# A change to a kernel

A Trainium2 kernel in raw Bass. Each change is traced through the code before it is run; then its result is given, and at the end why.

## The inputs

From the reference program:

~~~python
kernel_name = 'mk_gps_d2_gnn_r8_309ef2'
~~~

The reference program's inputs, by name, type and shape:

~~~text
x: float32 [1250, 1024]
src: int32 [20000]
dst: int32 [20000]
edge_type_2: int32 [20000]
L0_gnn_W: float32 [1024, 1024]
L0_gnn_b: float32 [1024]
L0_mix_W_qkv: float32 [1024, 3072]
L0_mix_gamma: float32 [1024]
L0_mix_beta: float32 [1024]
L0_mix_W_out: float32 [1024, 1024]
L0_mix_b_out: float32 [1024]
L0_ffn_w_gate: int32 [384, 1024]
L0_ffn_w_up: int32 [384, 1024]
L0_ffn_w_down: int32 [1024, 384]
L1_gnn_ln_weight: float32 [1024]
L1_gnn_W_rel: float32 [2, 1024, 286]
L1_gnn_W_root: float32 [1024, 286]
L1_gnn_conv_bias: float32 [286]
L1_gnn_wo_weight: float32 [286, 1024]
L1_mix_w_qkv: float32 [3072, 1024]
L1_mix_w_out: float32 [1024, 1024]
L1_mix_b_out: float32 [1024]
L1_ffn_Wg: float32 [1024, 8]
L1_ffn_W1: float32 [8, 1024, 256]
L1_ffn_b1: float32 [8, 256]
L1_ffn_W2: float32 [8, 256, 1024]
L1_ffn_b2: float32 [8, 1024]
~~~

## The kernel

This version passes the check below. Parts that the changes do not touch are left out, as marked.

~~~python
from contextlib import ExitStack
import numpy as np
import concourse.bass as bass
from concourse import mybir
F32 = mybir.dt.float32
F16 = mybir.dt.float16
I16 = mybir.dt.int16
I32 = mybir.dt.int32
U32 = mybir.dt.uint32
ALU = mybir.AluOpType
ACT = mybir.ActivationFunctionType
AX = mybir.AxisListType
NODES, DIM, EDGES = 1250, 1024, 20000
TN, NT = 128, 10
NP = TN * NT
LAST = NODES - TN * (NT - 1)
KD = DIM // 128
# ... lines 18 to 24 left out
NE, HE = 8, 256
# ... lines 26 to 36 left out
SLOTS = [("mix0_qkv", 3 * PAIRS // 2), ("gnn0", 4), ("mix0_out", 4), ("ffn_up", 3), ("ffn_down", 1),
         ("gnn1", 3), ("gnn1_out", 1), ("mix1_qkv", PAIRS), ("mix1_out", 4), ("moe", 2 * NE)]
ATT = 6 + 6 * NT
TILES = [("mix0", PAIRS * ATT + PAIRS // 2 * NT), ("gnn0", 4 * NT), ("mix0_out", 4 * NT), ("agg0", 2 * NT), ("ffn_up", 18),
         ("ffn_down", 2 * NT), ("gnn1", 5 * NT), ("gnn1_out", 2 * NT), ("mix1", PAIRS * 18),
         ("mix1_out", 4 * NT), ("gate", 30), ("moe", 26 * NE - 6)]
# ... lines 43 to 55 left out
        self.eng, self.sem, self.base, self.local, self.reg, self.per = eng, sem, 0, 0, None, 0
# ... lines 57 to 71 left out
def build_program(nc, A, out):
    with ExitStack() as ctx:
        def region(name, size):
            t = ctx.enter_context(nc.sbuf_tensor(name, [128, size // 2], F16))
            def view(off, dt, *shape, parts=128):
                n = int(np.prod(shape)) * (4 if dt in (F32, I32, U32) else 2)
# ... lines 78 to 87 left out
        def sb(name, shape, dt):
            return ctx.enter_context(nc.sbuf_tensor(name, shape, dt))
        def sem(name):
            return ctx.enter_context(nc.semaphore(name))
# ... lines 92 to 95 left out
        WR = region("WR", 12288 + 4 * 6144)
# ... lines 97 to 102 left out
        wst, wsti = WR(0, F32, 3072), WR(0, I32, 3072)
        wh = [WR(12288 + 12288 * s, F16, 3072) for s in range(2)]
# ... lines 105 to 115 left out
        ei = SR(S1 + 18432, I32, 3, ET, parts=EP)
        blki = SR(S1 + 18432 + 1920 + 1920, I32, ET, parts=EP)
# ... lines 118 to 125 left out
        smalli = SR(S1 + 28816, I32, NB, parts=EP)
# ... lines 127 to 159 left out
        XMh, XMl = R2(0, F16, KD, NP), R2(20480, F16, KD, NP)
# ... lines 161 to 163 left out
        b1t = SR(S1, F32, 2, NE)
# ... lines 165 to 167 left out
        wg_f = SR(S1 + 8768, F32, KD, NE)
        wg_h, wg_l = SR(S1 + 9024, F16, KD, NE), SR(S1 + 9152, F16, KD, NE)
        gs = [SR(S1 + 9280 + 320 * j, F32, NT, NE, parts=TN) for j in range(8)]
        g1 = [SR(S1 + 11840 + 40 * j, F32, NT, parts=TN) for j in range(4)]
        gid = SR(S1 + 12000, F32, NE, parts=TN)
        gsx = SR(S1 + 12032, F16, NT, SROWS, parts=TN)
        ident_h = SR(S1 + 13952, F16, 128)
        ident = sb("ident", [128, 128], F32)
        fold = sb("fold", [128, DH], F32)
        stats = sb("stats", [TN, 2, 2, 6], F32)
        mv = sb("mv", [TN, NT, 2], F32)
        rstd = sb("rstd", [TN, NT], F32)
        veps = sb("veps", [TN, NT], F32)
        halves = sb("halves", [TN, NT], F32)
        negm = sb("negm", [TN, NT], F32)
        units = sb("units", [128, 4], F32)
        tick = sb("tick", [TN, 2], F32)
        b1s = sb("b1s", [128, 2, 2], F32)
        nbias = sb("nbias", [TN, NT], F32)
        ssq = sb("ssq", [TN, NT], F32)
        rn = sb("rn", [TN, 2, NT], F32)
        deg = sb("deg", [TN, 3, NT], F32)
        st_ids = sb("st_ids", [1, NST], F32)
        st_off = sb("st_off", [1, NST], F32)
        st_offi = sb("st_offi", [1, NST], I32)
        lnw = sb("lnw", [128, KD], F32)
        dens = sb("dens", [TN, 4], F32)
        kvs = sb("kvs", [128, 2, 130], F32)
        ps = ctx.enter_context(nc.psum_tensor("ps", [128, 4, 512], F32))
        pt = ctx.enter_context(nc.psum_tensor("pt", [128, 2, 2, 512], F32))
        pb = [ps[:, 0:3, :].rearrange("p a b -> p (a b)"),
              pt[:, :, :, :].rearrange("p a b c -> p (a b c)")]
        edges_d = nc.dram_tensor("edges_sorted", (NST * ST, 2), F32, kind="Internal").ap()
        g0_d = nc.dram_tensor("g0_split", (TN, 2, NT, DIM), F16, kind="Internal").ap()
        bc_d = nc.dram_tensor("counts", (TN, NB, NP), I16, kind="Internal").ap()
        const_ready = sem("const_ready")
        w_loaded = sem("w_loaded")
        w_float = sem("w_float")
        w_split = sem("w_split")
        slot_begun = sem("slot_begun")
        mm_done = sem("mm_done")
        evac = sem("evac")
        hi_done = sem("hi_done")
        mv_ready = sem("mv_ready")
        st_ready = sem("st_ready")
        deg_ready, dis_ready, ms_ready, ms_root = sem("deg_ready"), sem("dis_ready"), sem("ms_ready"), sem("ms_root")
        z_normed, z_gained = sem("z_normed"), sem("z_gained")
        gb_loaded, g_hi, g_back = sem("gb_loaded"), sem("g_hi"), sem("g_back")
        g_saved = [sem(f"g_saved{r}") for r in range(4)]
        bc_clear = sem("bc_clear")
        z_ready = sem("z_ready")
        turn_done = sem("turn_done")
        turn_hi = sem("turn_hi")
        turn_lo = sem("turn_lo")
        dve_chain, act_chain, pool_chain = sem("dve_chain"), sem("act_chain"), sem("pool_chain")
        e_loaded = sem("e_loaded")
        e_total = sem("e_total")
        e_sums = sem("e_sums")
        e_pos = sem("e_pos")
        e_clear = sem("e_clear")
        e_moved = sem("e_moved")
        e_back = sem("e_back")
        shuffled = sem("shuffled")
        p_used = sem("p_used")
        acc_out = sem("acc_out")
        fold_done, fold_out = sem("fold_done"), sem("fold_out")
        b_loaded = sem("b_loaded")
        xr_loaded = [sem(f"xr_loaded{i}") for i in range(NT)]
        x_biased = sem("x_biased")
        g_ready = sem("g_ready")
        oh_ready = sem("oh_ready")
        oh_used = sem("oh_used")
        bc_saved = sem("bc_saved")
        t_ready = sem("t_ready")
        at_hi, at_lo = sem("at_hi"), sem("at_lo")
        sg_ready = sem("sg_ready")
        h_hi, h_done = sem("h_hi"), sem("h_done")
        zx_added = sem("zx_added")
        sq_done = sem("sq_done")
        c_loaded = [sem("c_loaded0"), sem("c_loaded1")]
        c_hi, c_lo = sem("c_hi"), sem("c_lo")
        rows_out = sem("rows_out")
        b_free = sem("b_free")
        lnw_loaded, iota_ready, l_loaded, rn_ready, y_min = sem("lnw_loaded"), sem("iota_ready"), sem("l_loaded"), sem("rn_ready"), sem("y_min")
        y_exp = sem("y_exp")
        y_done = sem("y_done")
        e_min, e_exp, e_relu, k_done = sem("e_min"), sem("e_exp"), sem("e_relu"), sem("k_done")
        kv_done, kv_out, o_done = sem("kv_done"), sem("kv_out"), sem("o_done")
        gate_w, gate_split, g_exp, g_mask, scores_ready = (sem("gate_w"), sem("gate_split"), sem("g_exp"),
                                                           sem("g_mask"), sem("scores_ready"))
# ... lines 258 to 263 stand in the diff
                eng.wait_ge(w_split, n)
            eng.dma_start(dst, src).then_inc(w_loaded, 16)
        def rows_of(i):
            return TN if i < NT - 1 else LAST
        def one(ap):
            return ap.rearrange("a p n -> p (a n)")
        def turn_view(s, blocks=KD, parts=128, width=TN):
            if blocks <= 4:
                return pt[0:parts, s, 0, 0:blocks * width].rearrange("p (k n) -> p k n", n=width)
            return pt[0:parts, s, :, 0:4 * width].rearrange("p b (k n) -> p b k n", n=width)
        def nodes_of(t, i):
            return t[:, :, bass.ds(i * TN, TN)].rearrange("p (b k) n -> p b k n", b=2)
        def row(t, i):
            return t[:, bass.ds(i, 1)].rearrange("p a n -> p (a n)")
        def piped(make, copy, eng, chain=None, per=0):
            make(0, 0)
            with eng.Fori(0, NT // 2 - 1) as j:
                if chain:
                    chain.enter(j, per)
                for s in range(2):
                    make(j * 2 + (s + 1), 1 - s)
                    copy(j * 2 + s, s)
            if chain:
                chain.leave(NT // 2 - 1)
            make(NT - 1, 1)
            copy(NT - 2, 0)
            copy(NT - 1, 1)
        NORM0 = {"ln0": 0, "lnO": NT, "ln1": 2 * NT, "ln2": 3 * NT, "ln3": 4 * NT}
        def norm_stats(ch, i, tile):
            s = i % 2
            nc.vector.bn_stats(stats[:, s, 0], tile[:, 0:512])
            ch.link(nc.vector.bn_stats(stats[:, s, 1], tile[:, 512:1024]))
            ch.add(nc.vector.tensor_copy(tick[:, 1:2], tick[:, 0:1]))
            nc.vector.bn_aggr(mv[:, i], stats[:, s].rearrange("p a b -> p (a b)")).then_inc(mv_ready, 1)
        def norm_scale(pool, ch, stage, i):
            pool.wait_ge(mv_ready, NORM0[stage] + i + 1)
            at = slice(i, i + 1)
            ch.add(nc.gpsimd.tensor_tensor(negm[:, at], mv[:, i, 0:1], units[0:TN, 0:1], ALU.mult))
            ch.link(nc.gpsimd.tensor_tensor(veps[:, at], mv[:, i, 1:2], units[0:TN, 1:2], ALU.add))
            ch.link(nc.gpsimd.tensor_tensor(rstd[:, at], veps[:, at], halves[:, 0:1], ALU.pow))
            nc.gpsimd.tensor_tensor(nbias[:, at], negm[:, at], rstd[:, at], ALU.mult).then_inc(st_ready, 1)
        def turn_lows(dve, stage, i, s, hi, lo, scale):
            dve.wait_ge(turn_hi, i + (H0[stage] + 1))
            nc.vector.scalar_tensor_tensor(nodes_of(lo, i), turn_view(s), scale, nodes_of(hi, i),
                                           ALU.mult, ALU.subtract).then_inc(turn_lo, 1)
        def norm_dve(dve, ch, stage, hi, lo, scale, src=X):
            for i in range(NT + 1):
                if i < NT:
                    norm_stats(ch, i, src[:, i])
                if i >= 1:
                    turn_lows(dve, stage, i - 1, (i - 1) % 2, hi, lo, scale)
        def norm_one(act, stage, i, src=X, signal=None, to=z):
            act.wait_ge(st_ready, NORM0[stage] + i + 1)
            nc.scalar.activation(to[i % 2][:, 0:DIM], src[:, i], ACT.Identity, bias=nbias[:, i:i + 1],
                                 scale=rstd[:, i:i + 1]).then_inc(signal or z_ready, 1)
        def copy_one(act, stage, i, hi, scale):
            act.wait_ge(turn_done, TURN0[stage] + i + 1)
            nc.scalar.activation(nodes_of(hi, i), turn_view(i % 2), ACT.Copy, scale=scale).then_inc(turn_hi, 1)
        def norm_act(act, stage, hi, scale, src=X):
            for i in range(NT):
                if i >= 2:
                    copy_one(act, stage, i - 2, hi, scale)
                norm_one(act, stage, i, src)
            for i in (NT - 2, NT - 1):
                copy_one(act, stage, i, hi, scale)
        def turn8(s, src=None):
            for k in range(KD):
                t = nc.tensor.transpose(pt[:, s, k // 4, k % 4 * TN:(k % 4 + 1) * TN],
                                        (z[s] if src is None else src)[:, k * 128:(k + 1) * 128], ident[0:TN, 0:TN])
            t.then_inc(turn_done, 1)
        def wait_ring(pe, T):
            if not isinstance(T, int) or T >= 4:
                pe.wait_ge(evac, T - 3)
        def three(o, terms):
            n, first = len(terms), None
            for k, (ah, al, bh, bl) in enumerate(terms):
                m = nc.tensor.matmul(o, ah, bh, start=(k == 0), stop=False)
                first = first or m
                nc.tensor.matmul(o, ah, bl, start=False, stop=False)
                m = nc.tensor.matmul(o, al, bh, start=False, stop=(k == n - 1))
            return first, m
        def gemm_nodes(pe, n, T, b, s, xh, xl, nk, width, chunks, kparts=None, tiles=range(NT)):
            pe.wait_ge(w_split, n + 1)
            kp = kparts or [128] * nk
            Wh, Wl = (w[s][:, 0:nk * width * chunks].rearrange("p (k n) -> p k n", k=nk) for w in (wh, wl))
            for i in tiles:
                for c in range(chunks):
# ... lines 351 to 353 left out
                    x, m = three(ps[0:TN, (b + t) % 4, 0:width],
# ... lines 355 to 358 left out
                    m.then_inc(mm_done, 1)
        def unit(pe, n, t, o, xh, xl, i):
            pe.wait_ge(w_split, n + 1)
            Wh, Wl = (w[n % 2][:, 0:2048].rearrange("p (k n) -> p k n", k=KD) for w in (wh, wl))
# ... lines 363 to 366 left out
            m.then_inc(mm_done, 1)
        def g_unit(pe, u):
            T = TILE0["gnn0"] + u
            wait_ring(pe, T)
            unit(pe, SLOT0["gnn0"] + u // NT, u, ps[0:TN, T % 4, 0:256], XTh, XTl, u % NT)
        def out_bank(u):
            return ps[0:TN, 3, 0:256] if u % 2 == 0 else pt[0:TN, 1, 1, 0:256]
        def gemm_features(pe, T, b, Wh, Wl, xh, xl, begin=False):
            for c, (off, w) in enumerate(CH):
                wait_ring(pe, T + c)
                x, m = three(ps[:, (b + c) % 4, 0:w],
# ... lines 378 to 380 left out
                m.then_inc(mm_done, 1)
# ... lines 382 to 386 left out
        def add_to_x(dve, T, b, i, cols, scale):
            dve.wait_ge(mm_done, T + 1)
            x = X[:, i, cols]
            nc.vector.scalar_tensor_tensor(x, ps[0:TN, b % 4, 0:x.shape[1]], scale, x,
# ... lines 391 to 399 left out
        def v0_pe_one(pe, d, T, i):
            n = SLOT0["mix0_qkv"] + 3 * d
            pe.wait_ge(w_split, n + 1)
            W = [w[n % 2][:, 0:2048].rearrange("p (k n) -> p k n", k=KD) for w in (wh, wl)]
            wait_ring(pe, T + i)
            at = slice(i * TN, (i + 1) * TN)
            a, b = three(ps[0:TN, (T + i) % 4, 0:256], [(XTh[:, k, at], XTl[:, k, at], W[0][:, k], W[1][:, k])
# ... lines 407 to 409 left out
            b.then_inc(mm_done, 1)
# ... lines 411 to 413 left out
        def v0_act_one(act, d, T, i):
            act.wait_ge(mm_done, T + i + 1)
            nc.scalar.activation(Vst[d % 2][:, i, :, 0:DH],
                                 ps[0:TN, (T + i) % 4, 0:256].rearrange("p (h d) -> p h d", h=4), ACT.Copy,
# ... lines 418 to 423 left out
        def v0_dve_one(dve, d, T, i):
            dve.wait_ge(hi_done, T + i + 1)
            nc.vector.scalar_tensor_tensor(
                Vst[d % 2][:, i, :, DH:128], ps[0:TN, (T + i) % 4, 0:256].rearrange("p (h d) -> p h d", h=4),
# ... lines 428 to 431 left out
        def qk0_pe(pe, p, T):
            n = SLOT0["mix0_qkv"] + 3 * (p // 2) + 1 + p % 2
            pe.wait_ge(w_split, n + 1)
            W = [w[n % 2][:, 0:2048].rearrange("p (k j n) -> p k j n", k=KD, j=2) for w in (wh, wl)]
            for j in range(2):
                for c, (off, w) in enumerate(CH):
                    t = 3 * j + c
                    wait_ring(pe, T + t)
                    a, b = three(ps[:, (T + t) % 4, 0:w], [(W[0][:, k, j], W[1][:, k, j], XTh[:, k, off:off + w],
# ... lines 441 to 443 left out
                    b.then_inc(mm_done, 1)
        def qk0_act(act, p, T):
            for j in range(2):
                for c, (off, w) in enumerate(CH):
                    t = 3 * j + c
                    act.wait_ge(mm_done, T + (t + 1))
                    if t == 0 and p > 0:
                        act.wait_ge(shuffled, p * SHUF)
                    nc.scalar.activation(scr[2 * j][:, off:off + w], ps[:, (T + t) % 4, 0:w], ACT.Copy,
                                         scale=QS / (XS * WS)).then_inc(hi_done, 1)
        def qk0_dve_one(dve, T, t):
# ... lines 455 to 457 left out
            nc.vector.scalar_tensor_tensor(scr[2 * j + 1][:, off:off + w], ps[:, (T + t) % 4, 0:w],
# ... lines 459 to 477 left out
        def attn_pe(pe, p, T, s):
            units = [(g, kb) for g in range(6) for kb in range(NT)]
            V, v0 = values_of(p)
            def score(u):
# ... lines 482 to 486 left out
                o, keys = ps[0:r, (T + u) % 4, 0:w], Kst[s][h][:, kb * TN:kb * TN + r]
                nc.tensor.matmul(o, keys, Qst[s][h][0][:, off:off + w], start=True, stop=False)
                nc.tensor.matmul(o, keys, Qst[s][h][1][:, off:off + w],
                                 start=False, stop=True).then_inc(mm_done, 1)
# ... lines 491 to 520 left out
        def attn_act(act, p, T, s):
            for u in range(60):
# ... lines 523 to 525 left out
                act.wait_ge(mm_done, T + (u + 1))
# ... lines 527 to 529 left out
                nc.scalar.activation(Ph[u % 4][0:r, 0:w], ps[0:r, (T + u) % 4, 0:w], ACT.Relu
# ... lines 531 to 545 left out
        def fold_act(act, p, h):
            act.wait_ge(fold_done, p * 2 + (h + 1))
            nc.scalar.activation(
                O0[:, :, bass.ds(p * 128 + h * DH, DH)].rearrange("p (a b) d -> p a b d", a=2),
                pt[0:TN, 1, :, 0:5 * DH].rearrange("p a (b d) -> p a b d", d=DH), ACT.Copy).then_inc(fold_out, 1)
        def attn_dve(dve, p, T, s):
            for u in range(6 * NT):
                w, r = CH[GROUPS[u // NT][1]][1], rows_of(u % NT)
                dve.wait_ge(hi_done, T + (u + 1))
                nc.vector.scalar_tensor_tensor(Pl[u % 4][0:r, 0:w], ps[0:r, (T + u) % 4, 0:w], 0.0, Ph[u % 4][0:r, 0:w],
# ... lines 556 to 584 left out
        MT1 = TILE0["moe"]
        def experts(eng, up, down):
            with eng.Fori(0, NE // 2 - 1) as j:
                for s in range(2):
                    up(eng, j * 2 + (s + 1), j * 52 + (MT1 + 26 * s), 1 - s, MT1 + 26 * s)
                    down(eng, j * 2 + s, j * 52 + (MT1 + 26 * s + 6), s, MT1 + 26 * s + 6)
            e, T = NE - 2, MT1 + 26 * (NE - 2)
# ... lines 592 to 596 left out
        def moe_up_pe(pe, e, T, s, b=None):
# ... lines 598 to 600 left out
            W = [w[par][:, 0:2048].rearrange("p (k n) -> p k n", k=KD) for w in (wh, wl)]
            for h in range(2):
                cols = slice(h * 128, (h + 1) * 128)
                gemm_features(pe, T + 3 * h, b + 3 * h, lambda k: W[0][:, k, cols], lambda k: W[1][:, k, cols],
                              XMh, XMl, begin=(h == 0))
        def moe_down_pe(pe, e, T, s, b):
            pe.wait_ge(m_done, e * 6 + 6)
            lastone = isinstance(e, int) and e == NE - 1
            n = e * 2 + (SLOT0["moe"] + 2) if not lastone else SLOT0["moe"] + 2 * NE - 1
# ... lines 610 to 620 left out
        def _(pe):
# ... lines 622 to 675 left out
            def gather(i, c):
# ... lines 677 to 680 left out
                _, m = three(ps[0:TN, T % 4, :],
                             [(ATh[s][:, k], ATl[s][:, k], G0[:, 0, k, c * 512:(c + 1) * 512],
                               G0[:, 1, k, c * 512:(c + 1) * 512]) for k in range(NT)])
                m.then_inc(mm_done, 1)
# ... lines 685 to 689 left out
            def ffn_up(u, h):
# ... lines 691 to 694 left out
                V = [half[n % 2][:, 0:2048].rearrange("p (k j n) -> p k j n", k=KD, j=2) for half in (wh, wl)]
                wait_ring(pe, t)
                pe.wait_ge(turn_lo, r1 + min(4 * c + 4, NT))
                x, m = three(ps[:, t % 4, 0:w], [(V[0][:, k, h], V[1][:, k, h], XTh[:, k, off:off + w],
# ... lines 699 to 701 left out
                m.then_inc(mm_done, 1)
# ... lines 703 to 745 left out
            with pe.Fori(0, NT // 2) as q:
                for r in range(NREL):
                    pe.wait_ge(c_lo, q * 2 + (r + 1))
                    for l in range(2):
# ... lines 750 to 752 left out
                        _, m = three(ps[0:TN, (T0 + t) % 4, 0:FFP],
                                     [(Bh[r][:, k, at], Bl[r][:, k, at], Hh[r][:, k], Hl[r][:, k])
                                      for k in range(NT)])
                        m.then_inc(mm_done, 1)
# ... lines 757 to 767 left out
            T0 = TILE0["mix1"]
            def qkv1(p, T, b, s):
                pe.wait_ge(w_split, p + (SLOT0["mix1_qkv"] + 1))
                W = [w[s].rearrange("p (k n) -> p k n", k=KD) for w in (wh, wl)]
                gemm_features(pe, T, b, lambda k: W[0][:, k, 0:128], lambda k: W[1][:, k, 0:128],
                              XTh, XTl, begin=True)
                for i in range(NT):
                    wait_ring(pe, T + (3 + i))
                    at = slice(i * TN, (i + 1) * TN)
                    _, m = three(ps[0:TN, (b + 3 + i) % 4, 0:256],
                                 [(XTh[:, k, at], XTl[:, k, at], W[0][:, k, 128:384], W[1][:, k, 128:384])
                                  for k in range(KD)])
                    m.then_inc(mm_done, 1)
            def attend1(p, T, b, s):
                pe.wait_ge(k_done, p * 13 + 13)
                for i in range(NT):
                    m = nc.tensor.matmul(pt[:, 0, s, 0:129], kf[s][0:rows_of(i), i], vf[s][0:rows_of(i), i], start=(i == 0),
                                         stop=(i == NT - 1))
                m.then_inc(kv_done, 1)
                pe.wait_ge(kv_out, p + 1)
                for a in range(5):
                    wait_ring(pe, T + a)
                    for l in range(2):
                        i = 2 * a + l
                        m = nc.tensor.matmul(ps[0:TN, (b + a) % 4, l * 130:(l + 1) * 130],
                                             qf[s][:, i * TN:(i + 1) * TN], kvs[:, s], start=True, stop=True)
                    m.then_inc(mm_done, 1)
            pairs1(pe, qkv1, attend1)
            T0 = TILE0["mix1_out"]
            n0, r0, r3 = SLOT0["mix1_out"], TURN0["tO"], TURN0["ln3"]
            def turnO(i):
                pe.wait_ge(turn_lo, r0 + i - 1)
                turn8(i % 2, O1[:, i])
            def out1(c, i):
                gemm_nodes(pe, n0 + c, T0 + NT * c, T0 + NT * c, c % 2, XTh, XTl, KD, 256, 1, tiles=[i])
            def turn3(i):
                pe.wait_ge(z_ready, Z0["ln3"] + i + 1)
                pe.wait_ge(turn_lo, r3 + i - 1)
                turn8(i % 2)
            pe.wait_ge(evac, T0)
            for i in range(3):
                turnO(i)
            for i in range(NT):
                if i + 3 < NT:
                    turnO(i + 3)
                pe.wait_ge(turn_lo, r0 + i + 1)
                out1(0, i)
            for c in (1, 2):
                for i in range(NT):
                    out1(c, i)
            for i in range(NT):
                out1(3, i)
                if i >= 3:
                    turn3(i - 3)
            T = TILE0["gate"]
            pe.wait_ge(gate_split, 1)
            wait_ring(pe, T)
            for i in range(NT):
                if 5 <= i < 8:
                    turn3(i + 2)
                pe.wait_ge(turn_lo, r3 + i + 1)
                at = slice(i * TN, (i + 1) * TN)
                _, m = three(ps[0:TN, T % 4, i * NE:(i + 1) * NE],
                             [(XMh[:, k, at], XMl[:, k, at], wg_h[:, k], wg_l[:, k]) for k in range(KD)])
            m.then_inc(mm_done, 1)
            moe_up_pe(pe, 0, MT0, 0)
            pe.wait_ge(scores_ready, 1)
            for a in range(3):
                t = TILE0["gate"] + 7 + a
                wait_ring(pe, t)
                for l in range(4 if a < 2 else 2):
                    m = nc.tensor.matmul(ps[0:SROWS, t % 4, l * TN:(l + 1) * TN], gsx[:, 4 * a + l],
                                         ident_h, start=True, stop=True)
                m.then_inc(mm_done, 1)
            pe.wait_ge(evac, TILE0["gate"] + 10)
            pe.wait_ge(b2_split, 1)
            for i in range(NT):
                for c in range(2):
                    t = TILE0["gate"] + 10 + 2 * i + c
                    wait_ring(pe, t)
# ... lines 848 to 853 stand in the diff
            for i in range(2):
                norm_one(act, "ln0", i)
            for i in range(NT + 3):
                if i < NT:
                    copy_one(act, "ln0", i, XTh, XS)
                    if i + 2 < NT:
                        norm_one(act, "ln0", i + 2)
                if i >= 3:
                    v0_act_one(act, 0, T0, i - 3)
            qk0_act(act, 0, T0 + NT)
            mix0(act, v0_act, qk0_act, attn_act)
            r0 = TURN0["lnO"]
            def norm(i):
                norm_one(act, "lnO", i, O0, z_normed)
            def g_high(u):
                act.wait_ge(evac, TILE0["gnn0"] + u + 1)
                if u >= 4:
                    act.wait_ge(g_saved[u % 4], 16 * (u // 4))
                nc.scalar.activation(gstage[u % 4][:, 0], gtmp[u % 2], ACT.Copy, scale=GS).then_inc(g_hi, 1)
            for i in range(2):
                norm(i)
            for i in range(NT):
                for u in range(4 * i, 4 * i + 4):
                    g_high(u)
                act.wait_ge(turn_done, r0 + i + 1)
                nc.scalar.activation(nodes_of(OT0h, i), turn_view(i % 2), ACT.Copy, scale=OS0).then_inc(turn_hi, 1)
                if i + 2 < NT:
                    norm(i + 2)
            for r in range(4):
                act.wait_ge(g_saved[r], 16 * NT)
            for st in range(NST):
                act.wait_ge(oh_used, st * 4 + 4)
                if st >= 2:
                    act.wait_ge(b_free, st - 1)
                nc.scalar.activation(rw[st % 2], pb[st % 2][0:TN, 0:BW], ACT.Copy).then_inc(rows_out, 1)
            T0, r0 = TILE0["agg0"], TURN0["agg0"]
            with act.Fori(0, NT // 2) as j:
                for s in range(2):
                    i = j * 2 + s
                    act.wait_ge(t_ready, i + 1)
                    act.wait_ge(mm_done, i * 2 + (T0 - 2))
                    nc.scalar.activation(ATh[s], t32, ACT.Copy).then_inc(at_hi, 1)
            act.wait_ge(bc_saved, 16)
            for i in range(2):
                norm_one(act, "ln1", i, to=z1)
            for i in range(4):
                copy_one(act, "ln1", i, XTh, XS)
                norm_one(act, "ln1", i + 2, to=z1)
            for u in range(9):
                T = TILE0["ffn_up"] + 2 * u
                w = CH[UP[u][1]][1]
                act.wait_ge(mm_done, T + 1)
                if u >= 2:
                    act.wait_ge(h_done, u - 1)
                nc.scalar.activation(sg[u % 2][:, 0:w], ps[:, T % 4, 0:w], ACT.Silu,
                                     scale=1.0 / (127.0 * XS)).then_inc(sg_ready, 1)
                if u < 3:
                    for i in (4 + 2 * u, 5 + 2 * u):
                        copy_one(act, "ln1", i, XTh, XS)
                        if i + 2 < NT:
                            norm_one(act, "ln1", i + 2, to=z1)
            for i in range(NT):
                if i >= 2:
                    copy_one(act, "ln2", i - 2, XTh, XS)
                    act.wait_ge(zx_added, i - 1)
                norm_one(act, "ln2", i)
                act.wait_ge(z_ready, Z0["ln2"] + i + 1)
                nc.scalar.activation(bcast[0], z[i % 2][:, 0:DIM], ACT.Square,
                                     accum_out=ssq[:, i:i + 1]).then_inc(sq_done, 1)
            for i in (NT - 2, NT - 1):
                copy_one(act, "ln2", i, XTh, XS)
            T0 = TILE0["gnn1"] + NT
            for r in range(NREL):
                for i in range(NT):
                    T = T0 + r * NT + i
                    act.wait_ge(mm_done, T + 1)
                    act.wait_ge(h_done, 9)
                    if r + i == 0:
                        act.wait_ge(rn_ready, 1)
                    nc.scalar.activation(Hh[r][:, i, 0:FF], ps[0:TN, T % 4, 0:FF], ACT.Copy,
                                         scale=rn[:, 1, i:i + 1]).then_inc(h_hi, 1)
            with act.Fori(0, NT // 2) as q:
                for r in range(NREL):
                    act.wait_ge(c_loaded[r], q * 16 + 16)
                    act.wait_ge(mm_done, q * 4 + (TILE0["gnn1"] + 3 * NT + 2 * r - 2))
# ... lines 939 to 946 left out
            def soft(T, b, E, s, view):
                e = s
                act.wait_ge(mm_done, T + 1)
                if not isinstance(E, int) or E >= 2:
                    act.wait_ge(k_done, E - 1)
                nc.scalar.activation(view(er[e]), view(ps[:, b % 4, :]), ACT.Relu,
# ... lines 953 to 959 left out
            norm_act(act, "ln3", XMh, XS)
            def up(eng, e, T, s, b=None):
                b = T if b is None else b
                nc.scalar.activation(b1s[:, s], (b1t[:, :, bass.ds(e, 1)] if not isinstance(e, int)
# ... lines 964 to 966 left out
                for h in range(2):
                    for c, (off, w) in enumerate(CH):
                        t = 3 * h + c
                        act.wait_ge(mm_done, T + (t + 1))
                        nc.scalar.activation(MHh[s][:, h, off:off + w], ps[:, (b + t) % 4, 0:w], ACT.Relu,
# ... lines 972 to 979 left out
        def _(pool):
# ... lines 981 to 1018 left out
            def split_high(s, width):
                ch.link(g.tensor_tensor(wh[s][:, 0:width], wst[:, 0:width],
                                        units[:, 3:4].to_broadcast([128, width]), ALU.mult))
            def split_low(s, width):
                g.tensor_tensor(wl[s][:, 0:width], wst[:, 0:width], wh[s][:, 0:width], ALU.subtract).then_inc(w_split, 1)
# ... lines 1024 to 1056 left out
            for n in range(2, 12):
# ... lines 1058 to 1061 left out
                for t in range((n - 2) * ET // 10, (n - 1) * ET // 10):
                    g.indirect_dma_start(edges_d, bass.IndirectOffsetOnAxis(pos[:, t:t + 1], 0),
# ... lines 1064 to 1085 left out
            pool.wait_ge(mm_done, TILE0["mix0_out"])
# ... lines 1087 to 1154 left out
        def _(sp):
# ... lines 1156 to 1200 left out
            sp.wait_ge(mm_done, TILE0["agg0"])
# ... lines 1202 to 1211 left out
            sp.wait_ge(mm_done, TILE0["gnn1"])
# ... lines 1213 to 1220 left out
            with sp.Fori(1, 5) as q:
                for r in range(NREL):
                    sp.wait_ge(c_lo, q * 2 + (r - 1))
                    sp.dma_start(Bi[r], bv[r, bass.ds(q, 1)].rearrange("q p b c -> p (q b) c")
                                 ).then_inc(c_loaded[r], 16)
            with sp.Fori(0, PAIRS) as i:
                load(sp, i + SLOT0["mix1_qkv"], wst, one(A["w_mix1"][bass.ds(i, 1)]))
# ... lines 1228 to 1235 left out
            for r in range(0, SROWS, 32):
                sp.dma_start(b2r[r:r + NE], A["L1_ffn_b2"]).then_inc(b2_loaded, 16)
            sp.dma_start(wg_f, A["L1_ffn_Wg"].rearrange("(k p) e -> p k e", p=128)).then_inc(gate_w, 16)
            sp.dma_start(gid, A["rev"].unsqueeze(0).to_broadcast([TN, NE])).then_inc(gate_w, 16)
            with sp.Fori(0, 2 * NE) as i:
                load(sp, i + SLOT0["moe"], wst[:, 0:2048], one(A["w_moe"][bass.ds(i, 1)]))
            for i in range(NT):
                sp.wait_ge(evac, MT1 + 26 * (NE - 1) + 2 * i + 2)
# ... lines 1244 to 1246 left out
        def _(dve):
# ... lines 1248 to 1312 left out
            def g_sum(u):
                T, cols = T0 + u, slice(u // NT * 256, u // NT * 256 + 256)
                dve.wait_ge(mm_done, T + 1)
                if u >= 2:
                    dve.wait_ge(g_ready, u - 1)
                stt(gtmp[u % 2], ps[0:TN, T % 4, 0:256], 1.0 / (XS * WS), bias_g[:, cols],
# ... lines 1319 to 1355 left out
            def add_rows(st):
                off = dve.value_load(st_offi[0:1, st:st + 1], min_val=0, max_val=(NB - 1) * NP)
# ... lines 1358 to 1360 left out
                rows = flat[:, bass.ds(off, BW)]
# ... lines 1362 to 1367 left out
            for st in range(NST):
                if st + 2 < NST:
                    hot(st + 2)
                if st in OUTS_AT:
# ... lines 1372 to 1374 left out
                    dve.wait_ge(mm_done, TILE0["mix0_out"] + u + 1)
# ... lines 1376 to 1403 left out
            def put(i, c):
                T, x = T0 + 2 * i + c, X[:, i, c * 512:(c + 1) * 512]
                dve.wait_ge(mm_done, T + 1)
                stt(x, ps[0:TN, T % 4, :], deg[:, 2, i:i + 1], x, ALU.mult, ALU.add).then_inc(evac, 1)
# ... lines 1408 to 1438 left out
            for u in range(9):
# ... lines 1440 to 1446 left out
                dve.wait_ge(mm_done, T + 2)
                dve.wait_ge(sg_ready, u + 1)
                h, hh = hf[u % 2][:, 0:w], HTh[:, UP[u][0], off:off + w]
                stt(h, ps[:, (T + 1) % 4, 0:w], 1.0 / (127.0 * XS), sg[u % 2][:, 0:w],
# ... lines 1451 to 1478 left out
            for i in range(NT):
                T = T0 + i
                dve.wait_ge(mm_done, T + 1)
                stt(y[:, i, 0:FF], ps[0:TN, T % 4, 0:FF], rn[:, 0, i:i + 1], cbias, ALU.mult,
                    ALU.add).then_inc(evac, 1)
            for r in range(NREL):
                for i in range(NT):
                    T = T0 + (r + 1) * NT + i
                    dve.wait_ge(h_hi, r * NT + i + 1)
                    stt(Hl[r][:, i, 0:FF], ps[0:TN, T % 4, 0:FF], rn[:, 1, i:i + 1], Hh[r][:, i, 0:FF],
# ... lines 1489 to 1494 left out
            def mean_add(q, r, c0):
                for l in range(2):
                    t = 3 * NT + 2 * r + l
                    T, b = q * 4 + (T0 + t), (T0 + t) % 4
                    dve.wait_ge(mm_done, T + 1)
                    o = ps[0:TN, b]
# ... lines 1501 to 1534 left out
            def first1(p, T, b, s):
                for t in range(13):
                    e = (s + t) % 2
                    E = p * 13 + t
                    bank = ps[:, (b + t) % 4]
# ... lines 1540 to 1552 left out
            def second1(p, T, b, s):
# ... lines 1554 to 1560 left out
                for a in range(5):
                    dve.wait_ge(mm_done, T + (a + 1))
                    dve.wait_ge(evac, T + a)
                    o = ps[0:TN, (b + a) % 4, 0:260].rearrange("p (l n) -> p l n", l=2)
# ... lines 1565 to 1567 left out
                    v.tensor_tensor(O1[:, 2 * a:2 * a + 2, bass.ds(p * 128, 128)]
# ... lines 1569 to 1585 left out
            for i in (1, 2):
                for k in range(NT):
                    out1(i, k)
            dve.wait_ge(b2_loaded, 48)
            ch.link(v.tensor_scalar(b2s, b2r, BS, None, ALU.mult))
            stt(b2s[64:64 + NE], b2r[64:64 + NE], BS, b2s[64:64 + NE], ALU.mult,
                ALU.subtract).then_inc(b2_split, 1)
            dve.wait_ge(gate_w, 48)
            ch.link(v.tensor_scalar(wg_h, wg_f, WS, None, ALU.mult))
            stt(wg_l, wg_f, WS, wg_h, ALU.mult, ALU.subtract).then_inc(gate_split, 1)
            for k in range(NT):
                out1(3, k)
                dve.wait_ge(evac, TILE0["mix1_out"] + 3 * NT + k + 1)
                norm_stats(ch, k, X[:, k])
                if k >= 4:
                    turn_lows(dve, "ln3", k - 4, k % 2, XMh, XMl, XS)
            for k in range(NT - 4, NT):
                turn_lows(dve, "ln3", k, k % 2, XMh, XMl, XS)
            for half in (*MHh, *MHl):
                ch.link(v.memset(half[:, :, NODES:NP], 0.0))
            T = TILE0["gate"]
            def wide(a):
                return a.unsqueeze(2).to_broadcast([TN, NT, NE])
            revs = gid.unsqueeze(1).to_broadcast([TN, NT, NE])
            dve.wait_ge(mm_done, T + 1)
            v.tensor_scalar(gs[0], ps[0:TN, T % 4, 0:NT * NE].rearrange("p (i e) -> p i e", e=NE),
                            1.0 / (XS * WS), None, ALU.mult).then_inc(evac, 1)
            dve.wait_ge(evac, T + 1)
            ch.link(v.tensor_reduce(g1[0], gs[0], AX.X, ALU.max))
            v.tensor_tensor(gs[1], gs[0], wide(g1[0]), ALU.subtract).then_inc(g_mask, 1)
            dve.wait_ge(g_exp, 1)
            ch.link(v.tensor_reduce(g1[1], gs[2], AX.X, ALU.add))
            ch.link(v.reciprocal(g1[1], g1[1]))
            ch.link(v.tensor_tensor(gs[3], gs[2], wide(g1[1]), ALU.mult))
            def pick(p, o):
                ch.link(v.tensor_reduce(g1[0], p, AX.X, ALU.max))
                ch.link(v.tensor_tensor(gs[4], p, wide(g1[0]), ALU.is_equal))
                ch.link(v.tensor_tensor(gs[4], gs[4], revs, ALU.mult))
                ch.link(v.tensor_reduce(g1[0], gs[4], AX.X, ALU.max))
                ch.link(v.tensor_tensor(o, gs[4], wide(g1[0]), ALU.is_equal))
            pick(gs[3], gs[6])
            ch.link(stt(gs[1], gs[6], -2.0, gs[3], ALU.mult, ALU.add))
            pick(gs[1], gs[7])
            ch.link(v.tensor_tensor(gs[6], gs[6], gs[7], ALU.add))
            ch.link(v.tensor_tensor(gs[3], gs[3], gs[6], ALU.mult))
            ch.link(v.tensor_reduce(g1[1], gs[3], AX.X, ALU.add))
            ch.link(v.reciprocal(g1[1], g1[1]))
            ch.link(v.tensor_tensor(gs[5], gs[3], wide(g1[1]), ALU.mult))
            ch.link(v.tensor_scalar(gsx[:, :, 0:NE], gs[5], SS, None, ALU.mult))
            ch.link(v.tensor_copy(gsx[:, :, 64:64 + NE], gsx[:, :, 0:NE]))
            ch.link(stt(gsx[:, :, 32:32 + NE], gs[5], SS, gsx[:, :, 0:NE], ALU.mult, ALU.subtract))
            v.tensor_scalar(gs[6], gs[5], 1.0 / WS, None, ALU.mult).then_inc(scores_ready, 1)
            dve.wait_ge(scores_ready, 1)
            def up(eng, e, T, s, b=None):
                b = T if b is None else b
                for h in range(2):
                    for c, (off, w) in enumerate(CH):
                        t = 3 * h + c
                        m = mr[t % 2][:, 0:w]
                        dve.wait_ge(m_hi, e * 6 + (t + 1))
                        v.tensor_scalar(m, ps[:, (b + t) % 4, 0:w], 1.0 / (XS * WS), b1t[:, h, bass.ds(e, 1)],
                                        ALU.mult, ALU.add).then_inc(evac, 1)
                        dve.wait_ge(evac, T + (t + 1))
                        stt(MHl[s][:, h, off:off + w], m, 0.0, MHh[s][:, h, off:off + w],
                            ALU.max, ALU.subtract).then_inc(m_done, 1)
            def down(eng, e, T, s, b):
                for i in range(NT):
                    for c in range(2):
                        t = 2 * i + c
                        x = X[:, i, c * 512:(c + 1) * 512]
                        dve.wait_ge(mm_done, T + (t + 1))
                        dve.wait_ge(evac, T + (t - 3))
                        stt(x, ps[0:TN, (b + t) % 4, :], gs[6][:, i, bass.ds(e, 1)], x,
                            ALU.mult, ALU.add).then_inc(evac, 1)
            up(dve, 0, MT0, 0)
            for a in range(3):
                t, w = TILE0["gate"] + 7 + a, (512, 512, 256)[a]
                dve.wait_ge(mm_done, t + 1)
                v.tensor_copy(scT[:, 512 * a:512 * a + w], ps[0:SROWS, t % 4, 0:w]).then_inc(evac, 1)
            T = TILE0["gate"] + 10
# ... lines 1666 to 1671 stand in the diff
    a = {n: np.ascontiguousarray(inputs[n]) for n in _INS}
    def kp(w):
        w = np.asarray(w)
        return w.reshape(w.shape[0] // 128, 128, -1).transpose(1, 0, 2)
    def chunks(w, n):
        w = kp(w)
        return np.ascontiguousarray(np.stack([w[:, :, i:i + n].reshape(128, -1) for i in range(0, w.shape[2], n)]))
    def pairs(w):
        w = kp(w).reshape(128, KD, 3, PAIRS, 128)
        return np.ascontiguousarray(w.transpose(3, 0, 1, 2, 4).reshape(PAIRS, 128, -1))
    heads = kp(inputs["L0_mix_W_qkv"]).reshape(128, KD, 3, DIM)
    order = []
    for d in range(PAIRS // 2):
        order.append(heads[:, :, 2, d * 256:(d + 1) * 256].reshape(128, -1))
        order += [heads[:, :, 0:2, p * 128:(p + 1) * 128].reshape(128, -1) for p in (2 * d, 2 * d + 1)]
    a["w_mix0"] = np.ascontiguousarray(np.stack(order))
    a["w_out0"] = chunks(inputs["L0_mix_W_out"], 256)
    a["w_gnn0"] = chunks(np.asarray(inputs["L0_gnn_W"]).T, 256)
    gate, up = (kp(np.asarray(inputs[n]).T).reshape(128, KD, 3, 128) for n in ("L0_ffn_w_gate", "L0_ffn_w_up"))
    a["w_up0"] = np.ascontiguousarray(np.stack([gate, up], 3).transpose(2, 0, 1, 3, 4).reshape(3, 128, -1))
    a["w_down0"] = np.ascontiguousarray(kp(np.asarray(inputs["L0_ffn_w_down"]).T).reshape(1, 128, -1))
    rel = np.asarray(inputs["L1_gnn_W_rel"])
    a["w_gnn1"] = np.ascontiguousarray(np.stack([kp(w).reshape(128, -1) for w in
                                                 (inputs["L1_gnn_W_root"], rel[0], rel[1])]))
    wo = np.asarray(inputs["L1_gnn_wo_weight"])
    rows = np.zeros((128, 3, DIM), np.float32)
    rows[:, 0], rows[:, 1], rows[256 - YOFF[2]:FF - YOFF[2], 2] = wo[0:128], wo[128:256], wo[256:FF]
    a["w_gnn1_out"] = rows.reshape(128, 3 * DIM)
    a["w_mix1"] = pairs(np.asarray(inputs["L1_mix_w_qkv"]).T)
    a["w_out1"] = chunks(np.asarray(inputs["L1_mix_w_out"]).T, 256)
    w1 = [kp(w).reshape(128, -1) for w in np.asarray(inputs["L1_ffn_W1"])]
    w2 = [kp(w).reshape(128, -1) for w in np.asarray(inputs["L1_ffn_W2"])]
    order = [w1[0]]
    for e in range(NE - 1):
        order += [w1[e + 1], w2[e]]
    a["w_moe"] = np.ascontiguousarray(np.stack(order + [w2[NE - 1]]))
    a["b1"] = np.ascontiguousarray(np.asarray(inputs["L1_ffn_b1"]).reshape(NE, 2, 128).transpose(2, 1, 0))
    a["ln_weight"] = np.ascontiguousarray(np.asarray(inputs["L1_gnn_ln_weight"]).reshape(KD, 128).T)
    a["rev"] = np.arange(NE, 0, -1, dtype=np.float32)
    return a
def kernel(**inputs):
    import concourse.bacc as bacc
    from concourse.bass_utils import run_bass_kernel_spmd
    arrays = lay_out(inputs)
    nc = bacc.Bacc("TRN2", target_bir_lowering=False, num_devices=1)
    A = {n: nc.dram_tensor(f"in_{n}", v.shape, mybir.dt.from_np(v.dtype), kind="ExternalInput").ap()
         for n, v in arrays.items()}
    out = nc.dram_tensor("out_0", (NODES, DIM), F32, kind="ExternalOutput").ap()
    build_program(nc, A, out)
    r = run_bass_kernel_spmd(nc, [{f"in_{n}": v for n, v in arrays.items()}], core_ids=[0])
    return r.results[0]["out_0"]
~~~

## The check

Each version is built for the chip and then run in the instruction-level simulator with its race detector on. The run must end, and the outputs must be finite and agree with the reference within bounds. A version can fail by a data race, a semaphore race, a deadlock, NaN or inf, wrong values, a read of memory that it has not written, or a refusal by the build. The simulator fills memory that was never written with NaN and refuses most reads of bytes that still belong to an earlier tile. The race detector takes semaphore waits and drains, with what follows from them, as order. Queue order serves between TensorE's matmuls and transposes, except in the row-tile case below; on another engine it does not order a compute instruction's write after an earlier compute instruction's read, whatever the distance. It also counts as data races, when nothing orders them, two engines on one PSUM bank and 32-partition quadrant, reads included; two matmuls from different row tiles of one tiling mode into one bank and quadrant; and two Pool instructions in which different Q7 cores both read or both write the same 16 partitions, the cores being counted from each operand's start partition. A wait on an engine's compute instruction covers its earlier compute instructions. Most reads of SBUF or PSUM bytes last written under another tensor's name are refused, padding included.

## Change 1, to the kernel above

~~~diff
--- before.py
+++ after.py
@@ -258,6 +258,8 @@
         b1_ready, b2_clear, b2_loaded, b2_split = sem("b1_ready"), sem("b2_clear"), sem("b2_loaded"), sem("b2_split")
         m_hi, m_done = sem("m_hi"), sem("m_done")
         stored = sem("stored")
+        tt_ready = sem("tt_ready")
+        tt = sb("tt", [1, 4], I32)
         block = ctx.enter_context(nc.Block())
         def load(eng, n, dst, src):
             if not isinstance(n, int) or n > 0:
@@ -848,6 +850,11 @@
                     nc.tensor.matmul(ps[0:TN, t % 4, :], scT[:, i * TN:(i + 1) * TN],
                                      b2s[:, c * 512:(c + 1) * 512], start=True, stop=True).then_inc(mm_done, 1)
             experts(pe, moe_up_pe, moe_down_pe)
+            pe.wait_ge(tt_ready, 1)
+            ve = nc.tensor.value_load(tt[0:1, 0:1], min_val=0, max_val=7)
+            Wd = wh[1][:, 0:2048].rearrange("p (e k n) -> p e k n", e=8, k=2)
+            nc.tensor.matmul(ps[0:TN, 0, 0:128], XMh[:, 0, 0:128], Wd[:, bass.ds(ve, 1), 0].rearrange("p a n -> p (a n)"), start=True, stop=False)
+            nc.tensor.matmul(ps[0:TN, 0, 0:128], Wd[:, bass.ds(ve, 1), 1].rearrange("p a n -> p (a n)"), XMh[:, 0, 0:128], start=False, stop=True).then_inc(mm_done, 1)
         @block.scalar
         def _(act):
             T0 = TILE0["mix0"]
@@ -1666,6 +1673,7 @@
             whole_nodes(T, T, 512, 2, lambda T, b, k, c: add_to_x(dve, T, b, k, slice(c * 512, (c + 1) * 512),
                                                                   1.0 / (SS * BS)))
             experts(dve, up, down)
+            v.memset(tt[:, :], 3).then_inc(tt_ready, 1)
 _INS = ["x", "src", "dst", "edge_type_2", "L0_gnn_b", "L0_mix_gamma", "L0_mix_beta", "L0_mix_b_out",
         "L1_gnn_conv_bias", "L1_mix_b_out", "L1_ffn_Wg", "L1_ffn_b2"]
 def lay_out(inputs):
~~~

### Trace

1. Hunks in order.
 - Hunk 1 adds semaphore `tt_ready` and SBUF tensor `tt`, [1, 4] I32 (16 bytes of payload).
 - Hunk 2, PE queue after `experts(...)`: wait on `tt_ready`, `value_load` of `tt[0:1, 0:1]`, view `Wd` of `wh[1]`, and two matmuls into `ps[0:TN, 0, 0:128]` (bank 0, all four quadrants). The first has a moving operand at a register offset, the second a stationary one. The second increments `mm_done`.
 - Hunk 3, DVE queue after `experts(dve, up, down)`: memset of `tt` to 3, then `tt_ready` +1.

2. Who writes `tt` before PE reads it? `v.memset(tt[:, :], 3).then_inc(tt_ready, 1)` writes all four int32 words under the name `tt`. `pe.wait_ge(tt_ready, 1)` stands before `value_load`. The increment rides on the memset, so it fires on completion. The loaded value is 3, within `min_val=0, max_val=7`. This closes.

3. Can the wait deadlock? The memset follows DVE's last `down`, which waits on `mm_done` from PE's last expert. Those matmuls precede the new wait on PE. DVE waits on nothing that comes after it, so no cycle appears. `tt_ready` has one increment and one wait.

4. Shapes. `wh[1][:, 0:2048]` splits as e=8, k=2, n=128: 8·2·128 = 2048. `Wd[:, bass.ds(ve, 1), 0]` is [128, 1, 128], flattened to [128, 128]. With ve=3 the offset is 3·256 = 768 elements, and k=1 starts at 896; the maximum, 7·256+128+128 = 2048, stays inside. `XMh[:, 0, 0:128]` is [128, 128]. Both products are 128×128 over K=128, F16 by F16, to F32 in 512 bytes of one bank. Partitions come from dim 0 alone. Legal.

5. Is `wh[1]` stable and written? Slots with PAIRS=8 (DIM 1024 in 128-wide pairs): 12+4+4+3+1+3+1+8+4 = 40 before moe, then 16, so the last is slot 55, of odd parity. `n = ... SLOT0["moe"] + 2 * NE - 1` = 55 is the last expert's down weight in buffer 1. Its w_split wait is in omitted lines, but the down matmuls consume that weight and precede the new ones; `mm_done` gates the DVE adds, and the memset follows. The printed SP loop `sp.Fori(0, 2 * NE)` issues no slot 56, so no later split overwrites `wh[1]`. `split_low` increments after `split_high` is linked, so the high half is complete. The load width is 2048, matching the view.

6. Does `XMh` columns 0:128 hold data? `norm_act(act, "ln3", XMh, XS)` copies tile 0, and PE passed `pe.wait_ge(turn_lo, r3 + i + 1)` for i=0 before the gate. The expert code reads `XMh` and writes `MHh`, `MHl` and `X`. No printed line rewrites it.

7. Bank 0 conflict? The last readers are DVE's `stt(x, ps[0:TN, (b + t) % 4, :], ...)` in `down`: t=16 to 19 covers all four banks. Could a late DVE read overlap the new matmul? The memset comes after them on DVE, and a wait on an engine's compute instruction covers its earlier compute instructions. ACT reads bank 0 in the last `up`; DVE's `dve.wait_ge(m_hi, e * 6 + (t + 1))` passed before its own part, so ACT is ordered through DVE. Closed by `pe.wait_ge(tt_ready, 1)`.

8. Accumulation. `start=True` on the first clears the bank's bits over all four quadrants; the second, `start=False, stop=True`, adds onto the same 128 columns. The Trainium skill says matmuls start and complete in program order. No other group is open in bank 0, since the last matmul of each carried `stop=True`. Values are finite, and nothing reads the result afterwards.

9. The extra `mm_done` increment. Every printed wait is `wait_ge` on a smaller count, and the increment follows all others on PE. Nobody after `experts` waits for a higher value, and no base in `TILE0` shifts. It cannot release a wait early.

10. Outputs. SP stores `X` after `evac` counts; the new code touches neither `X` nor `evac`. The DVE memset is a 4-byte dtype in SBUF on one partition, with no inputs.

11. Build. PE already runs `Fori`, so it has register loops; `dve.value_load` shows the same call on DVE. Could the stationary load reject a register offset? The Trainium skill states no such refusal, and the deciding lowering is not printed, so some doubt remains. The added SBUF is small; the total cannot be formed from the printed lines.

12. Weighing: no data or semaphore race, no cycle, no uninitialised read was found. The riskiest new access is the matmul write to bank 0 against DVE's last evacuations, closed by `pe.wait_ge(tt_ready, 1)` behind the memset. The residue is the builder's treatment of a register-addressed stationary operand and PE's `value_load`. The forecast is a pass, with a build refusal the next likeliest.

Verdict before the run: it passes the check (chance of passing: 84 in 100).

### Result

The version passed the check.

## Why change 1 passed

A near version deadlocked:

~~~text
DeadlockException: Deadlock detected!
simulate(): machine quiescent with 5 timeline(s) still parked — deadlock:
  The program has branches, so an instruction said to be still to come may never run.
  Core 0: PE is stuck at I-15929 (EventSemaphore, just before kernel.py:855): evac (Sem106) is 1192 and must be >= 1198. Everything found on this core that adds to it has run; DVE I-25879 (TensorScalarPtr, kernel.py:1259) is the last in program order.
  Core 0: SP is stuck at I-25893 (EventSemaphore, just after kernel.py:1252): barrier_Pool_Activation_PE_DVE_SP_release (Sem97) is 0 and must be >= 1. PL I-25896 (EventSemaphore) would add 4, but comes 1 instruction after I-25895, where PL is stuck.
[cut]
~~~

From that version to this one:

~~~diff
--- before.py
+++ after.py
@@ -851,5 +851,4 @@
                                      b2s[:, c * 512:(c + 1) * 512], start=True, stop=True).then_inc(mm_done, 1)
             experts(pe, moe_up_pe, moe_down_pe)
-            pe.wait_ge(evac, MT1 + 26 * NE)
             pe.wait_ge(tt_ready, 1)
             ve = nc.tensor.value_load(tt[0:1, 0:1], min_val=0, max_val=7)
~~~

The likeliest break is PE's new write to PSUM bank 0, `ps[0:TN, 0, 0:128]`, overtaking DVE's last evacuations of that bank, and reading `tt` before it is written. Both are closed by `pe.wait_ge(tt_ready, 1)`. The increment rides on `v.memset(tt[:, :], 3)`, which DVE issues after `experts(dve, up, down)`, and by the check's rule a wait on an engine's compute instruction covers its earlier compute instructions. ACT's last bank reads come in through DVE's `dve.wait_ge(m_hi, ...)`.

The near version had one more line, `pe.wait_ge(evac, MT1 + 26 * NE)`. Its message says `evac` is 1192 and must be >= 1198, and that everything found that adds to it has run. The gap of 6 is in the code: `("moe", 26 * NE - 6)` gives 202 tiles, not 208, because expert 0's six up tiles are counted before `MT1`, in the gate group's 30. So `MT1` is 990 and the last tile brings `evac` to 990 + 202 = 1192. The passing store wait agrees: `MT1 + 26 * (NE - 1) + 2 * i + 2` at i = 9 is also 1192.

PE waited for increments that no instruction makes, so it never reached the `tt_ready` wait. Removing the line removes the unreachable count and loses no order. The deciding arithmetic comes from the code, and the message confirms it.

The trace in hindsight. The forecast was right. Steps 2, 3 and 7 decided it: the semaphore rides on the memset, no cycle forms, and that memset follows DVE's last bank reads. The recounts hold: 40 slots before moe and slot 55 last, 2048 columns, offset 768, and t = 16 to 19 covering four banks. Step 5 rested partly on left-out lines for the last `w_split` wait and for the value of `PAIRS`. Step 11 left open whether the build takes PE's `value_load` and a register-addressed stationary operand; the pass settles that for this build. It settles nothing about the chip, which was not run.

To carry over. When a wait for "everything evacuated" is added after a software-pipelined loop, sum the increments actually made, with a prologue counted in another group, before trusting a per-iteration product. When it is replaced by one increment on a later instruction of the evacuating engine, check that this instruction follows the last evacuation and is a compute instruction or a drain, or stands behind a wait or drain that covers that evacuation.
